# A change to a kernel

A Trainium2 kernel in raw Bass. Each change is traced through the code before it is run; then its result is given, and at the end why.

## The inputs

From the reference program:

~~~python
kernel_name = 'mk_vit_tower_cls_d1_tok_img256_r4_bac19c'
~~~

The reference program's inputs, by name, type and shape:

~~~text
x: float32 [8, 64, 128, 64]
cls_tok: float32 [1, 1, 64]
L0_tok_W: float32 [64, 1152]
L0_attn_WQ: float32 [64, 64]
L0_attn_WK: float32 [64, 64]
L0_attn_WV: float32 [64, 64]
L0_ffn_Wr: float32 [64, 8]
L0_ffn_br: float32 [8]
L0_ffn_W1: float32 [8, 64, 64]
L0_ffn_b1: float32 [8, 64]
L0_ffn_g1: float32 [8, 64]
L0_ffn_be1: float32 [8, 64]
L0_ffn_m1: float32 [8, 64]
L0_ffn_v1: float32 [8, 64]
L0_ffn_W2: float32 [8, 64, 64]
L0_ffn_b2: float32 [8, 64]
L0_ffn_g2: float32 [8, 64]
L0_ffn_be2: float32 [8, 64]
L0_ffn_m2: float32 [8, 64]
L0_ffn_v2: float32 [8, 64]
L0_ffn_Wo: float32 [8, 64, 64]
L0_ffn_bo: float32 [8, 64]
~~~

## The kernel

This version passes the check below. Parts that the changes do not touch are left out, as marked.

~~~python
from contextlib import ExitStack
import numpy as np
import concourse.bass as bass
from concourse import mybir
F32 = mybir.dt.float32
F32R = mybir.dt.float32r
ALU = mybir.AluOpType
ACT = mybir.ActivationFunctionType
AX = mybir.AxisListType.X
NB, C, T, V = 8, 64, 128, 64
D = 64
NTOK = 16
PATCH = 16
STEP = 8
S = V * NTOK
# ... lines 16 to 20 left out
NEXP, NPAIR = 8, 4
CH = 512
QG = 4
SCALE = 1.0 / np.sqrt(D)
# ... lines 25 to 36 left out
def tower(nc, x, cls_tok, tok_W, WQ, WK, WV, Wr, br, W1, b1, g1, be1, m1, v1,
# ... lines 38 to 45 left out
    with ctx:
        XW = sb("XW", [128, NPAIR * (S + 128)])
        X1 = sb("X1", [128, 4096])
        X = [x_[:, 0:4096].rearrange("p (j r v) -> p j r v", j=16, r=4) for x_ in (XW, X1)]
        WB = XW[:, 0:4096].rearrange("p (e s) -> p e s", e=NEXP)
        Z = sb("Z", [128, S])
# ... lines 52 to 58 left out
        bo2 = sb("bo2", [64, 2, D])
# ... lines 60 to 67 left out
        PT = [sb(f"PT{g}", [128, 4 * (g + 1), CH]) for g in range(2)]
        UT = sb("UT", [128, CH])
# ... lines 70 to 73 left out
        E2T = sb("E2T", [128, NB, CH])
        h1 = [h_.rearrange("p (c a s) -> p c a s", c=2, a=NPAIR)
              for h_ in (sb("h1", [128, 2 * NPAIR * CH])[:, :], X1[:, :])]
# ... lines 77 to 93 left out
        W1f = sb("W1f", [128, NEXP * D])
        W2f = sb("W2f", [128, NPAIR, D])
        Wof = sb("Wof", [128, NEXP, D])
        c2sel = sb("c2sel", [64, NEXP * 24])
# ... lines 98 to 104 left out
        s1, c1 = bn_s[:, 0, :], bn_c[:, 0, :]
# ... lines 106 to 129 left out
        dgs, s2B = Hs[:, 0:CH], Hs[:, CH:CH + NPAIR * D]
# ... lines 131 to 134 left out
        wT = EPs[:, 0:CH]
        wTc = EPs[0:NEXP, CH:CH + 128]
        e2tok = e232[:, :, :].rearrange("p (i c) d -> p c i d", c=2)
        O32 = [xc, xc2]
        t2 = [[PT[1][:, e, :] for e in range(NEXP)],
              [(EPs[:, CH * e:CH * e + CH] if e < 4 else t2b[:, e - 4, :]) for e in range(NEXP)]]
        yT = [UT, Z[:, 0:CH]]
        Sp = [pb(f"Sp{i}", [128, 2 * CH]) for i in range(2)]
# ... lines 143 to 149 stand in the diff
        ld_first, ld_w0, ld_w, ld_ffn, ld_bn, st_cls = (
            sem(n) for n in "ld_first ld_w0 ld_w ld_ffn ld_bn st_cls".split())
        ld_x = [sem(f"ld_x{q}") for q in range(2)]
        ld_xa = [sem(f"ld_xa{q}") for q in range(2)]
        eye2_done, turn_low, turn_high, turn_pad, wodd_ready, wevn_ready, odd_done = (
            sem(n) for n in "eye2_done turn_low turn_high turn_pad wodd_ready wevn_ready odd_done".split())
        y_ready, z_done, zt_ready, h_done = (
            sem(n) for n in "y_ready z_done zt_ready h_done".split())
# ... lines 158 to 163 left out
        s_ready, negm_done, exp_done, tri_done, p_done, pt_ready, pt_done = (
            sem(n) for n in "s_ready negm_done exp_done tri_done p_done pt_ready pt_done".split())
# ... lines 166 to 172 left out
        e2_done, facc_done, e2t_ready, e2t_done = (
            sem(n) for n in "e2_done facc_done e2t_ready e2t_done".split())
        passed_pool, passed_dve, passed_pe = (
            sem(n) for n in "passed_pool passed_dve passed_pe".split())
        l1_ready, h1_done, l2_ready, t_done = (
            sem(n) for n in "l1_ready h1_done l2_ready t_done".split())
        l3_ready, y_done, ysum_done, tr_ready, o_done, hw_done = (
            sem(n) for n in "l3_ready y_done ysum_done tr_ready o_done hw_done".split())
        oc_done = sem("oc_done")
        st_out = [sem(f"st_out{i}") for i in range(2)]
        once = {
            "pool_steps": """const_set const_set const_set const_set ag_z gwp_z bo_z wr_z u0_z pick_made pick_made pick_made c_var c_rstd bn_var bn_m bn_rstd bn_scale bn_ms bn_shift
                bn_c2z bn_diag bn_w2
                k_h1 k_h2 t_pvs k_var k_rstd t_varA t_rstdA t_varB t_rstdB c_t""".split(),
            "act_steps": """c_sq a_copied a_copied a_copied a_copied bn_Tc c_e0Tc
# ... lines 188 to 197 stand in the diff
        def nth(step, n):
            engine, = (steps for steps in once.values() if step in steps)
            return [0, *(place + 1 for place, name in enumerate(engine) if name == step)][max(n, 0)]
        def up_to_last(batches):
            return min(batches, NB) if isinstance(batches, int) else batches
        def at(value):
            return max(value, 0) if isinstance(value, int) else value
# ... lines 205 to 215 left out
        def l2_bank(b, p):
            if (b, p) == (0, 1):
                return yP[0]
# ... lines 219 to 223 left out
        def _(sp):
# ... lines 225 to 228 left out
            def load_first(b):
                src = x[b, :, :, :].rearrange("c (j h r) v -> c j h (r v)", h=2, r=4)
                for js, done in ((slice(0, 9), ld_xa[b]), (slice(9, 16), ld_x[b])):
# ... lines 232 to 243 left out
            for half in range(2):
                sp.dma_start(W1f[64 * half:64 * half + 64, :].rearrange("p (e h) -> p e h", e=NEXP),
                               W1.rearrange("e d h -> d e h")).then_inc(ld_ffn, 16)
            for half in range(2):
                sp.dma_start(W2f[64 * half:64 * half + 64, :, :],
                               W2.rearrange("(a s) h k -> s h a k", s=2)[half, :, :, :]).then_inc(ld_ffn, 16)
            sp.dma_start(Wof[0:64, :, :], Wo.rearrange("e h k -> h e k")).then_inc(ld_ffn, 16)
            for s in range(2):
                sp.dma_start(Wof[64:128, 1 - s:NEXP:2, :], Wo.rearrange("(a s) h k -> s h a k", s=2)[s, :, :, :]).then_inc(ld_ffn, 16)
            sp.wait_ge(pool_steps, nth("wr_z", 1))
            for c in range(2):
                sp.dma_start(WrB[64 * c:64 * c + 64, NEXP * c:NEXP * c + NEXP], Wr).then_inc(ld_ffn, 16)
            for c in range(2):
                sp.dma_start(bo2[NEXP * c:NEXP * c + NEXP, c, :], bo).then_inc(ld_ffn, 16)
            sp.dma_start(brB[:, :], br.rearrange("(a e) -> a e", a=1).to_broadcast([128, NEXP])).then_inc(ld_ffn, 16)
# ... lines 259 to 275 left out
        def _(pool):
# ... lines 277 to 283 left out
            pool.memset(bo2[:, :, :], 0.0).then_inc(pool_steps, 1)
# ... lines 285 to 383 left out
            def body(b, q, first=False, last=False, after_pairs=False):
                late, end = 1 if first else 0, 1 if last else 0
# ... lines 386 to 434 left out
            for name, half in (("A", slice(0, QG)), ("B", slice(QG, NT))):
                pool.wait_ge(dve_steps, nth("t_ss" + name, 1))
                pool.tensor_scalar(st2[:, 2, half], st2[:, 1, half], 1.0 / D, EPS_LN, ALU.mult, ALU.add).then_inc(pool_steps, 1)
                pool.wait_ge(pool_steps, nth("t_var" + name, 1))
                pool.tensor_tensor(st2[:, 3, half], st2[:, 2, half], cst[:, 8:8 + QG], ALU.pow).then_inc(pool_steps, 1)
            def resid(b, c):
                hb = Hb(b, QG * c, QG)
                pool.tensor_tensor(hb, hb, wob[:, QG * c:QG * c + QG, :], ALU.add).then_inc(hw_done, 1)
# ... lines 443 to 446 left out
            pool.tensor_tensor(h2c[:, :], h2c[:, :], wob[0:8, NT, :], ALU.add).then_inc(hw_done, 1)
# ... lines 448 to 451 left out
        def _(act):
            def copy(dst, src):
                return act.activation(dst, src, ACT.Copy)
# ... lines 455 to 461 left out
            copy(sumO[:, 0:4, :], Sp[0][:, 0:4 * D].rearrange("p (r d) -> p r d", d=D)).then_inc(odd_done, 1)
            copy(sumO[64:128, 4, :], Sp[0][64:128, 4 * D:5 * D]).then_inc(odd_done, 1)
            act.wait_ge(dve_steps, nth("c_cent", 1))
            act.activation(e0B[:, :], c1B[:, :], ACT.Square).then_inc(act_steps, 1)
            act.wait_ge(pe_steps, nth("a_ready", 1))
            for i in range(2):
                copy(A32[:, i, :], M1[:, 0:D]).then_inc(act_steps, 1)
            copy(AT32[:, :], M1[0:64, D:2 * D]).then_inc(act_steps, 1)
            copy(WVT[:, :], M1[:, 2 * D:3 * D]).then_inc(act_steps, 1)
            def z_copy(b):
                act.wait_ge(y_ready, at(b + 1))
                act.wait_ge(zt_ready, at(b))
                copy(Zv, M0[:, :].rearrange("p (n v) -> p v n", n=NTOK)).then_inc(z_done, 1)
            def h_copy(b):
                act.wait_ge(zt_ready, at(b + 1))
                copy(Hb(b).rearrange("p (c i) d -> p c i d", c=2), M0[:, :].rearrange("p (i c d) -> p c i d", c=2, d=D))\
                    .then_inc(h_done, 1)
# ... lines 479 to 481 left out
            def et_copy(b, q, bank=M1):
                act.wait_ge(et_ready, at(b + 1))
                copy(eT[q][:, :], bank[:, 0:CH]).then_inc(et_done, 1)
            def sr_copy(b, q, place_=PTp[1][:, 384:384 + 2 * NT]):
                act.wait_ge(sr_ready, at(b + 1))
                act.wait_ge(a0_done, at(2 * (b - 1)))
                act.activation(sr[q][:, :, :], place_.rearrange("p (t s) -> p t s", s=2), ACT.Copy,
                               scale=-SCALE).then_inc(sr_done, 1)
            def g_copies(b, q):
                act.wait_ge(g_ready, at(b + 1))
                copy(G[q][:, 0:CH], PTp[0][:, :]).then_inc(g0_done, 1)
                copy(G[q][:, CH:S], PTp[1][:, :]).then_inc(g1_done, 1)
            def g_copy(b, q, first=False):
                act.wait_ge(g_ready, at(b + 1))
                if first:
                    copy(G[q][:, 0:CH], M1[:, :]).then_inc(g0_done, 1)
                copy(G[q][:, CH:S], PTp[0][:, :]).then_inc(g1_done, 1)
                if not first:
                    copy(G[q][:, 0:CH], M1[:, :]).then_inc(g0_done, 1)
            def expo(b, q, t):
                act.wait_ge(negm_done, at(8 * b + t + 1))
                act.wait_ge(p_done, at(8 * b + t - 1))
                n = 128 * t
                act.activation(EP[:, t % 2, n:n + 128], W4[t % 4][:, n:n + 128], ACT.Exp, bias=negm[q][:, t:t + 1],
                               scale=-1.0).then_inc(exp_done, 1)
                if t > 0:
                    act.activation(EP[:, t % 2, 0:n], W4[t % 4][:, 0:n], ACT.Exp, bias=negm[q][:, t:t + 1],
                                   scale=-1.0).then_inc(left_done, 1)
            def pt_copy(b, t):
                for i, k0, n in chunks(t):
# ... lines 512 to 515 left out
                    copy(PT[g][:, k0:k0 + n, 128 * tq:128 * tq + 128],
                         PTp[i % 2][:, 0:128 * n].rearrange("p (k q) -> p k q", q=128)).then_inc(pt_done, 1)
            def u_copy(b, g):
                act.wait_ge(u_ready, at(2 * b + g + 1))
                act.wait_ge(o_ready, at(2 * b + g - 1))
                if g == 0:
                    act.wait_ge(pool_steps, nth("u0_z", 1))
                    copy(U2[0][0:64, :], M1[0:64, :]).then_inc(u_done, 1)
                    copy(U2[0][64:128, 128:CH], M1[64:128, 128:CH]).then_inc(u_done, 1)
                else:
                    copy(U2[1][:, :], M1[:, :]).then_inc(u_done, 1)
# ... lines 527 to 530 left out
                act.wait_ge(n2_cent, at(b + 1))
                act.wait_ge(e2t_ready, at(b))
                act.activation(e232[:, :, :], xc2[:, :, :], ACT.Square).then_inc(n2_sq, 1)
# ... lines 534 to 542 stand in the diff
            h_copy(0)
            act.wait_ge(pe_steps, nth("c_e0T", 1))
            copy(e0T[:, :], M1[0:64, 3 * D:3 * D + 128]).then_inc(act_steps, 1)
            ln1_sq(0, 0)
            act.wait_ge(pe_steps, nth("bn_rows", 1))
            copy(s2B, Q0[:, 0:NPAIR * D]).then_inc(act_steps, 1)
            act.wait_ge(pool_steps, nth("bn_c2z", 1))
            for s, c2 in enumerate((Q0, Q1)):
                act.activation(negc2[0:64, s:NEXP:2], c2[0:64, 256:260], ACT.Copy, scale=-1.0).then_inc(act_steps, 1)
                act.activation(negc2[64:128, 1 - s:NEXP:2], c2[64:128, 256:260], ACT.Copy, scale=-1.0).then_inc(act_steps, 1)
            for s, c2 in enumerate((Q0[0:64, 256:260], Q1[0:64, 256:260])):
                copy(c2sel[:, 25 * s + 8::50], c2).then_inc(act_steps, 1)
            et_copy(0, 0)
            g_copy(0, 0, first=True)
            act.wait_ge(pe_steps, nth("c_vec", 1))
            act.wait_ge(pool_steps, nth("ag_z", 1))
            for c in range(2):
                copy(agT[64 * c:64 * c + 64, 2 * c:2 * c + 2], Q0[64 * c:64 * c + 64, 384:386]).then_inc(act_steps, 1)
            copy(ag[:, :, :], Q0[:, 0:2 * D].rearrange("p (a d) -> p a d", a=2)).then_inc(act_steps, 1)
            copy(v0B[:, :], Q0[:, 2 * D:3 * D]).then_inc(act_steps, 1)
# ... lines 563 to 565 left out
            def pairs(b, q):
# ... lines 567 to 575 left out
                et_copy(b + 1, 1 - q, Sp[0])
# ... lines 577 to 588 left out
                pt_copy(b, 6)
                expo(b + 1, 1 - q, 0)
                pt_copy(b, 7)
# ... lines 592 to 597 stand in the diff
                    if t > 0:
# ... lines 599 to 604 stand in the diff
                        et_copy(b + 1, 1 - q)
                    if t == 4 + late and not last:
                        g_copy(b + 1, 1 - q)
                    if t == 7 and y_next:
                        z_copy(b + 2)
                    if t == 0 and after_pairs:
# ... lines 611 to 615 left out
                    if t == 7 and y_next:
# ... lines 617 to 619 left out
                    if t == late and not last and not after_pairs:
                        ln1_sq(b + 1, 1 - q)
                    if not first:
# ... lines 623 to 634 stand in the diff
                        if t == 7 and last:
                            class_exp(b, 1)
                            e2t_copy(b - 1, M0)
                        elif t == 7:
                            e2t_copy(b - 1, M1)
                    if t == 5:
# ... lines 641 to 659 stand in the diff
            ln1_sq(2, 0)
            with act.Fori(0, NB // 2 - 2) as j:
                pairs(2 * j + 1, 1)
                pairs(2 * j + 2, 0)
            pairs(NB - 3, 1)
            body(NB - 2, 0, y_next=False, after_pairs=True)
            body(NB - 1, 1, last=True, y_next=False)
# ... lines 667 to 670 left out
            act.wait_ge(pe_steps, nth("t_u46", 1))
            act.wait_ge(o_ready, 2 * NB - 2)
            copy(UT[:, 0:3 * 128], M1[:, 0:3 * 128]).then_inc(act_steps, 1)
            pt_copy(b, NT - 1)
            last_sq("A", slice(0, QG))
            act.wait_ge(pe_steps, nth("t_u7", 1))
            copy(UT[:, 3 * 128:CH], M0[:, 0:128]).then_inc(act_steps, 1)
            h1_half(0, 3, 0)
            act.wait_ge(pe_steps, nth("k_eT", 1))
            copy(e2cT[:, :], PTp[0][0:64, 128:136]).then_inc(act_steps, 1)
            copy(f64[:, :], PTp[0][0:64, 144:272]).then_inc(act_steps, 1)
            last_sq("B", slice(QG, NT))
            h1_half(0, 3, 1)
            h1_pair(1, 0)
            h1_pair(1, 1)
            e2t_copy(b, M1)
            h1_pair(1, 2)
            act.wait_ge(dve_steps, nth("q_sub", 1))
            act.activation(gl9[:, :, :], gl9[:, :, :], ACT.Exp).then_inc(act_steps, 1)
            h1_pair(1, 3)
            act.wait_ge(pe_steps, nth("q_wT", 1))
            copy(wT[:, 0:256], M0[:, 0:256]).then_inc(act_steps, 1)
# ... lines 693 to 699 stand in the diff
                copy(yT[b % 2][:, :], Q0 if b == NB - 1 else M1).then_inc(y_done, 1)
            act.wait_ge(pe_steps, nth("c_l3", 1))
            copy(yTc[:, :], M1[0:64, 128:136]).then_inc(act_steps, 1)
            h1_pair(2, 0)
            h1_pair(2, 1)
            for b in range(1, NB):
                y_copy(b - 1)
                for n in range(6 + 4 * b, min(10 + 4 * b, NPAIR * NB)):
                    h1_pair(n // NPAIR, n % NPAIR)
            y_copy(NB - 1)
        @block.vector
        def _(dve):
            dve.wait_ge(ld_first, 32)
            dve.tensor_tensor(eye2[:, :], ident[:, 0:D], ident[:, D:2 * D], ALU.add).then_inc(eye2_done, 1)
# ... lines 714 to 722 left out
            dve.tensor_scalar(c1B[:, :], c0B[:, :], st[:, 0, 0:1], None, ALU.add).then_inc(dve_steps, 1)
            dve.wait_ge(wevn_ready, 1)
            dve.wait_ge(odd_done, 2)
            sumE = Sp[0][:, CH:CH + 5 * D].rearrange("p (r d) -> p r d", d=D)
            dve.tensor_tensor(Wef[:, 0:4, 0, :], sumE[:, 0:4, :], sumO[:, 0:4, :], ALU.add).then_inc(dve_steps, 1)
# ... lines 728 to 733 left out
            def ln1_centre(b):
                dve.wait_ge(h_done, at(b + 1))
# ... lines 736 to 740 left out
                dve.tensor_tensor(xc[:, :, :], Hb(b), bc(st[:, 0, :], D), ALU.add).then_inc(n1_cent, 1)
# ... lines 742 to 754 left out
            def smax(b, q, t):
                dve.wait_ge(s_ready, at(8 * b + t + 1))
                dve.wait_ge(pt_ready, at(NCH * (b - 1) + 2 * t + 6 if t < 4 else NCH * b + t - 3))
                dve.tensor_scalar(W4[t % 4], Sp[t % 2][:, :], -SCALE, sr[q][:, place(t), 0:1], ALU.mult, ALU.min,
                                  accum_out=negm[q][:, t:t + 1]).then_inc(negm_done, 1)
            def mask(b, q, t):
# ... lines 761 to 764 left out
                dve.scalar_tensor_tensor(out=W4[t % 4][:, 0:n], in0=W4[t % 4][:, 0:n], scalar=0.0, in1=EP[:, t % 2, 0:n],
                                         op0=ALU.not_equal, op1=ALU.mult,
                                         accum_out=rsum[q][:, t:t + 1]).then_inc(p_done, 1)
            def class_arg(b, q, g):
                ts = slice(QG * g, QG * g + QG)
                dve.wait_ge(negm_done, at(8 * b + 4 * g + 4))
                dve.scalar_tensor_tensor(out=pz[:, 0, :], in0=sr[q][:, g:NT:2, 0], scalar=-1.0, in1=negm[q][:, ts],
                                         op0=ALU.mult, op1=ALU.add).then_inc(p0_arg, 1)
            def p0_rest(b, q, g):
# ... lines 774 to 778 left out
                dve.wait_ge(p_done, at(8 * b + 4 * g + 4))
                dve.scalar_tensor_tensor(out=pz[:, 3, :], in0=rsum[q][:, ts], scalar=EPS_SUM, in1=pz[:, 2, :],
                                         op0=ALU.add, op1=ALU.add).then_inc(tot_done, 1)
# ... lines 782 to 791 left out
            def ln2_centre(b):
# ... lines 793 to 798 left out
                dve.tensor_tensor(xc2[:, :, :], Hb(b), bc(st2[:, 0, :], D), ALU.add).then_inc(n2_cent, 1)
# ... lines 800 to 812 left out
            def class_max():
                dve.wait_ge(pe_steps, nth("k_r0T", 1))
                dve.tensor_reduce(clsS[:, 0:1], M0[0:8, 0:128], AX, ALU.min).then_inc(dve_steps, 1)
                dve.wait_ge(dve_steps, nth("k_max", 1))
                dve.tensor_scalar(clsS[:, 1:2], w00[0:8, 0:1], -SCALE, clsS[:, 0:1], ALU.mult, ALU.min).then_inc(dve_steps, 1)
                dve.wait_ge(dve_steps, nth("k_max2", 1))
                dve.scalar_tensor_tensor(out=clsS[:, 2:3], in0=w00[0:8, 0:1], scalar=SCALE, in1=clsS[:, 1:2],
                                         op0=ALU.mult, op1=ALU.add).then_inc(dve_steps, 1)
            def class_weight():
# ... lines 822 to 824 left out
                dve.wait_ge(dve_steps, nth("k_p0", 1))
                dve.tensor_scalar(clsS[:, 5:6], clsS[:, 4:5], EPS_SUM, None, ALU.add).then_inc(dve_steps, 1)
                dve.wait_ge(dve_steps, nth("k_tot", 1))
                dve.reciprocal(clsS[:, 5:6], clsS[:, 5:6]).then_inc(dve_steps, 1)
                dve.wait_ge(dve_steps, nth("k_rc", 1))
                dve.tensor_tensor(clsS[:, 6:7], clsS[:, 4:5], clsS[:, 5:6], ALU.mult).then_inc(dve_steps, 1)
            def class_centre():
                dve.wait_ge(pool_steps, nth("k_h2", 1))
                dve.reduce_sum(clsS[:, 7:8], h2c[:, :], AX).then_inc(dve_steps, 1)
                dve.wait_ge(dve_steps, nth("k_sum", 1))
                dve.tensor_scalar(clsS[:, 8:9], clsS[:, 7:8], -1.0 / D, None, ALU.mult).then_inc(dve_steps, 1)
                dve.wait_ge(dve_steps, nth("k_mean", 1))
                dve.tensor_scalar(ccx[:, :], h2c[:, :], clsS[:, 8:9], None, ALU.add).then_inc(dve_steps, 1)
# ... lines 838 to 870 left out
            def body(b, q, first=False, last=False, y_next=True, after_pairs=False):
                late, end = 1 if first else 0, 1 if last else 0
                for t in range(NT):
                    if t < NT - 1 and not (t == 0 and after_pairs):
# ... lines 875 to 877 left out
                    if not (t < 2 and after_pairs):
# ... lines 879 to 881 left out
                    if not last:
                        if t == late and not after_pairs:
                            ln1_centre(b + 1)
                        if t == (0 if after_pairs else 1 + late):
# ... lines 886 to 890 left out
                    if not first:
# ... lines 892 to 895 left out
                        if t == 2 + end:
                            o_norm(b - 1, 1)
                        if t == 3 + end:
                            ln2_centre(b - 1)
                        if t == 5 and not last:
                            ln2_ss(b - 1)
                    if t == 4:
# ... lines 903 to 912 stand in the diff
                        ln2_e(b - 1)
                    if last:
# ... lines 915 to 937 left out
            body(NB - 2, 0, y_next=False, after_pairs=True)
            body(NB - 1, 1, last=True, y_next=False)
            b = NB - 1
            p0_rest(b, 1, 1)
            def last_centre(name, half):
                dve.tensor_scalar(st2[:, 0, half], st2[:, 0, half], -1.0 / D, None, ALU.mult).then_inc(dve_steps, 1)
                dve.wait_ge(dve_steps, nth("t_mean" + name, 1))
                dve.tensor_tensor(xc2[:, half, :], Hb(b, half.start, QG), bc(st2[:, 0, half], D), ALU.add).then_inc(dve_steps, 1)
# ... lines 946 to 948 left out
            def last_add(t, o):
                dve.scalar_tensor_tensor(out=H[:, b, D * t:D * t + D], in0=o, scalar=pz[:, 3, t - QG:t - QG + 1],
                                         in1=H[:, b, D * t:D * t + D], op0=ALU.mult, op1=ALU.add,
# ... lines 952 to 961 left out
            dve.wait_ge(pe_steps, nth("t_o46", 1))
# ... lines 963 to 967 left out
            dve.wait_ge(pe_steps, nth("t_o7", 1))
# ... lines 969 to 972 left out
            dve.wait_ge(e2t_done, NB - 1)
            dve.wait_ge(facc_done, NB - 1)
            dve.tensor_tensor(facc[:, 0, :], facc[:, 0, :], E2T[:, b - 1, :], ALU.add).then_inc(facc_done, 1)
            dve.wait_ge(e2t_ready, NB - 1)
            last_e(0, A).then_inc(dve_steps, 1)
            dve.wait_ge(pe_steps, nth("c_l1", 1))
            dve.tensor_tensor(h1c[:, :, :], PTp[1][:, 352:384].rearrange("p (a n) -> p a n", n=8), bc(s1, 8), ALU.mult).then_inc(dve_steps, 1)
            dve.wait_ge(dve_steps, nth("c_hs", 1))
            dve.tensor_tensor(h1c[:, :, :], h1c[:, :, :], bc(c1, 8), ALU.add).then_inc(dve_steps, 1)
# ... lines 982 to 984 left out
            dve.wait_ge(pe_steps, nth("q_lf", 1))
            dve.scalar_tensor_tensor(out=gl9[:, :, :], in0=M0[:, 0:72].rearrange("p (t e) -> p t e", e=NEXP), scalar=1.0 / NB,
                                     in1=bct(brB[:, :], 9), op0=ALU.mult, op1=ALU.add).then_inc(dve_steps, 1)
            dve.wait_ge(pe_steps, nth("q_lg", 1))
            dve.wait_ge(dve_steps, nth("q_lga", 1))
            dve.scalar_tensor_tensor(out=gl9[:, 0:NT, :], in0=M0[:, 0:64].rearrange("p (t e) -> p t e", e=NEXP),
                                     scalar=1.0 / NB, in1=gl9[:, 0:NT, :], op0=ALU.mult, op1=ALU.add).then_inc(dve_steps, 1)
# ... lines 992 to 995 left out
            dve.wait_ge(pe_steps, nth("c_l2", 1))
# ... lines 997 to 1051 left out
        def _(pe):
            ON = dict(start=True, stop=True)
# ... lines 1054 to 1074 left out
            def y_part(b, n, j0):
# ... lines 1076 to 1080 left out
                for c in range(2):
                    vs = slice(32 * c, 32 * c + 32)
                    rows = slice(64 * c, 64 * c + 64)
# ... lines 1084 to 1122 left out
            def g_pair(b, q, late=0):
                pe.wait_ge(et_done, at(b + 1))
                pe.wait_ge(pt_done, at(NCH * (b - 1) + 3 + 2 * late))
                for c in range(2):
                    rows = slice(64 * c, 64 * c + 64)
# ... lines 1128 to 1140 left out
            def g_quarters(b, q):
# ... lines 1142 to 1144 left out
                for s in range(2):
                    for c in range(2):
                        rows = slice(64 * c, 64 * c + 64)
# ... lines 1148 to 1154 left out
            def score(b, q, t):
# ... lines 1156 to 1161 left out
                for s in range(2):
                    for c in range(2):
                        rows = slice(64 * c, 64 * c + 64)
# ... lines 1165 to 1197 left out
            def u_group(b, q, g, lo=0, hi=None, paired=False):
# ... lines 1199 to 1205 left out
                elif lo == 0:
# ... lines 1207 to 1210 left out
                    else:
                        pe.wait_ge(e2t_done, at(b))
# ... lines 1213 to 1225 left out
            def e2_turn(b, bank, paired=False):
                pe.wait_ge(e2_done, at(b + 1))
                if paired:
                    pe.wait_ge(negm_done, at(8 * (b + 2) + 1))
# ... lines 1230 to 1237 left out
            for row in (0, 64):
                pe.matmul(M1[row:row + 64, 0:D], qkv[:, 0, :], qkv[:, 1, :], **ON)
                ins = pe.matmul(M1[row:row + 64, 2 * D:3 * D], qkv[:, 2, :], ident[0:64, 0:64], **ON)
# ... lines 1241 to 1253 left out
            for s in range(2):
                pe.matmul(Q0[64 * s:64 * s + 64, 0:NPAIR * D], onesf[:, 0:64],
                          dgs.rearrange("p (a n) -> p a n", a=NPAIR)[:, :, 64 * s:64 * s + 64], **ON)
            for c in range(2):
                for s in range(2):
                    rows = slice(64 * s, 64 * s + 64)
                    ins = pe.matmul((Q0, Q1)[s][64 * c:64 * c + 64, 256:260], ident[rows, rows], bn_c[rows, 1, :], **ON)
# ... lines 1261 to 1267 left out
            for c in range(2):
                pe.matmul(Q0[64 * c:64 * c + 64, 384:385], AT32[:, :], e0T[:, 0:1], **ON)
            pe.matmul(Q0[:, 385:386], A32[0:64, :, :], e0T[:, 0:1], **ON)
            pe.matmul(Q0[:, 0:D], e0T[:, :], AT32[:, :], **ON)
            pe.matmul(Q0[:, D:2 * D], e0T[:, :], A32[0:64, 0, :], **ON)
            pe.matmul(Q0[:, 2 * D:3 * D], e0T[:, :], WVT[0:64, :], **ON).then_inc(pe_steps, 1)
            score(0, 0, 0)
            pe.wait_ge(act_steps, nth("c_ag", 2))
            sr_turn(0, 0)
            pe.wait_ge(act_steps, nth("c_vecc", 2))
# ... lines 1278 to 1303 stand in the diff
                    if t < NT - 2:
                        score(b, q, t + 2)
                    if t == 0 and first:
# ... lines 1307 to 1312 left out
                        if t >= NT - 2:
                            score(b + 1, 1 - q, t - (NT - 2))
                    if t == 1 and last:
# ... lines 1316 to 1327 stand in the diff
                        for n in ((), (0, 1) if first else (1,), (2, 3), (4,), (5,), (6,), (7,), ())[t]:
                            y_piece(b + 2, q, n)
                        if t == 7:
                            z_turn(b + 2)
                    if t == 3 + late and not last:
                        g_pair(b + 1, 1 - q, late)
                    if t == 4 + late:
# ... lines 1335 to 1355 stand in the diff
                        pe.wait_ge(h1_done, 2)
                        pe.transpose(M0[0:8, 0:128], r0min[:, :], ident[:, :]).then_inc(pe_steps, 1)
            def pairs(b, q, y_more=True):
# ... lines 1359 to 1387 left out
                p_turn(b, 7, paired=True)
                e2_turn(b - 1, Sp[0], paired=True)
# ... lines 1390 to 1395 stand in the diff
            y_piece(3, 1, 1)
            with pe.Fori(0, NB // 2 - 2) as j:
                pairs(2 * j + 1, 1)
                pairs(2 * j + 2, 0)
            pairs(NB - 3, 1, y_more=False)
            body(NB - 2, 0, y_next=False)
# ... lines 1402 to 1423 stand in the diff
                elif b == 0 and p == 1:
                    pe.wait_ge(dve_steps, nth("q_wbc", 1))
# ... lines 1426 to 1429 left out
                if (b, p) == (NB - 2, 3):
                    pe.wait_ge(h1_done, 8 * (NB - 1) + 6)
                pe.wait_ge(h1_done, at(8 * b + 2 * p + 2))
                for c in range(2):
                    for s in range(2):
                        rows = slice(64 * s, 64 * s + 64)
                        half = 64 * (1 - s if c else s)
                        ins = pe.matmul(l2_bank(b, p)[c][half:half + 64, :], W2f[rows, p, :], h1[b % 2][rows, c, p, :], **ON)
                        if s == 1:
                            ins.then_inc(l2_ready, 1)
            def layer3(b, j):
# ... lines 1441 to 1445 left out
                elif j == 0:
                    pe.wait_ge(h1_done, 8 * NB)
                pe.wait_ge(t_done, at(8 * b + 2 * j + 2))
                if b == NB - 1:
                    for c in range(2):
                        ins = pe.matmul(Q0[64 * c:64 * c + 64, :], Wof[:, 2 * j + c, :], t2[b % 2][2 * j + c],
                                        start=(j == 0), stop=(j == NPAIR - 1), skip_group_check=True)
                    ins.then_inc(l3_ready, 1)
                    return
                for c in range(2):
                    for h in range(2):
                        rows = slice(64 * h, 64 * h + 64)
                        ins = pe.matmul(yP[b // (NB - 1)][h][64 * c:64 * c + 64, :], Wof[rows, 2 * j + c, :], t2[b % 2][2 * j + c][rows, :],
                                        start=(j == 0), stop=(j == NPAIR - 1), skip_group_check=True)
                ins.then_inc(l3_ready, 1)
            def turn_out(b):
                if b < NB - 1:
                    pe.wait_ge(ysum_done, at(b + 1))
                else:
                    pe.wait_ge(y_done, at(b + 1))
                for i in range(QG):
                    ins = pe.transpose(yP[b // (NB - 1)][0][:, 128 * i:128 * i + 128], yT[b % 2][:, 128 * i:128 * i + 128], ident[:, :])
                ins.then_inc(tr_ready, 1)
            def weight_rows(i):
                if i < 2:
                    pe.wait_ge(h1_done, 14 + 2 * i)
                else:
                    pe.wait_ge(act_steps, nth("q_bcc", i - 1))
                for r in range(2):
                    rows = slice(64 * r, 64 * r + 64)
                    ins = pe.matmul(L1p[i % 2][r], pick[rows, i, :, :], wT[rows, :], **ON)
                ins.then_inc(pe_steps, 1)
            pe.wait_ge(act_steps, nth("t_u46c", 1))
            for i in range(3):
                ins = pe.matmul(M1[:, D * i:D * i + D], UT[:, 128 * i:128 * i + 128], WVT[:, :], **ON)
            ins.then_inc(pe_steps, 1)
            pe.wait_ge(pt_done, NCH * NB)
            pe.wait_ge(e2t_done, NB - 1)
            u_last(3, 3, M0, 0)
            layer1(0, 3)
            pe.wait_ge(dve_steps, nth("k_e2", 1))
            pe.transpose(PTp[0][0:64, 128:136], e2c[:, :], ident[0:8, 0:8])
            pe.matmul(PTp[0][0:64, 144:272], e2c[:, :], onesf[0:8, 0:128], **ON).then_inc(pe_steps, 1)
            pe.wait_ge(act_steps, nth("t_u7c", 1))
            pe.matmul(M0[:, 128:128 + D], UT[:, 3 * 128:CH], WVT[:, :], **ON).then_inc(pe_steps, 1)
            layer1(1, 0)
# ... lines 1492 to 1500 left out
            pe.matmul(M0[:, 64:72], f64[:, :], WrB[0:64, 0:NEXP], **ON).then_inc(pe_steps, 1)
            e2_turn(b, M1)
            layer1(1, 2)
            pe.wait_ge(e2t_done, at(NB))
# ... lines 1505 to 1509 left out
            for p in range(NPAIR):
                for s in range(2):
                    rows = slice(64 * s, 64 * s + 64)
# ... lines 1513 to 1520 left out
            pe.transpose(M0[0:NEXP, 256:384], gw9[:, NT, :], ident[:, :]).then_inc(pe_steps, 1)
# ... lines 1522 to 1527 left out
            pe.matmul(M1[:, 0:D], wTc[:, :], bo2[0:NEXP, 0, :], **ON).then_inc(pe_steps, 1)
# ... lines 1529 to 1588 left out
~~~

## The check

Each version is built for the chip and then run in the instruction-level simulator with its race detector on. The run must end, and the outputs must be finite and agree with the reference within bounds. A version can fail by a data race, a semaphore race, a deadlock, NaN or inf, wrong values, a read of memory that it has not written, or a refusal by the build. The simulator fills memory that was never written with NaN and refuses most reads of bytes that still belong to an earlier tile.

## Change 1, to the kernel above

~~~diff
--- before.py
+++ after.py
@@ -143,7 +143,7 @@
         PTp = [pb(f"PTp{i}", [128, CH]) for i in range(2)]
         MM = pb("MM", [128, 2 * CH])
         M0, M1 = MM[:, 0:CH], MM[:, CH:2 * CH]
-        L1p = [[Sp[i][:, CH * c:CH * c + CH] for c in range(2)] for i in range(2)]
+        L1p = [[Sp[i][:, CH * c:CH * c + CH] for c in range(2)] for i in (1, 0)]
         L2p = [[PTp[0][:, :], PTp[1][:, :]], L1p[0]]
         yP = [[M0, M1], L1p[1]]
         Q0, Q1 = L1p[1]
@@ -188,10 +188,10 @@
                 bn_row bn_neg bn_neg bn_neg bn_neg bn_c2 bn_c2 c_ag c_ag c_vecc c_vecc
                 k_exp k_sq t_u46c t_sqA t_u7c k_eTc q_cmc t_sqB q_exp q_wTa q_wTc q_bcc q_bcc q_bcc q_bcc c_y""".split(),
             "dve_steps": """c_sum c_mean c_cent wef_done wef_done wef_done c_ss c_e0 c_w00p c_w00
-                bn_bo k_max k_max2 k_neg k_p0 k_tot k_rc k_a0 k_sum k_mean k_cent bn_bo k_ss
+                bn_bo bn_bo k_max k_max2 k_neg k_p0 k_tot k_rc k_a0 k_sum k_mean k_cent k_ss
                 t_sumA t_meanA t_centA t_h46 t_h46 t_h46 t_ssA k_e2 t_h7 t_meanB t_centB t_ssB t_e c_hs c_ha c_h1
                 q_lga q_lgb q_mx q_sub c_m c_m q_sum q_rc q_w q_w q_wc q_wTd q_wbc""".split(),
-            "pe_steps": """a_ready bn_T c_e0T bn_rows c_vec q_bo k_r0T q_bo t_u46 t_o46 t_u7 k_eT t_o7 c_l1 q_lf q_lg c_l2
+            "pe_steps": """a_ready bn_T c_e0T bn_rows c_vec q_bo k_r0T t_u46 t_o46 t_u7 k_eT t_o7 c_l1 q_lf q_lg c_l2
                 q_wT q_bc q_wb q_bc q_bc q_bc c_l3 c_tr""".split(),
         }
         pool_steps, act_steps, dve_steps, pe_steps = (sem(engine) for engine in once)
@@ -534,9 +534,9 @@
             def e2t_copy(b, bank):
                 act.wait_ge(e2t_ready, at(b + 1))
                 copy(E2T[:, bass.ds(b, 1), :], bank[:, 0:CH].unsqueeze(1)).then_inc(e2t_done, 1)
-            def h1_first(p, c):
-                act.wait_ge(l1_ready, 2 * p + c + 1)
-                act.activation(h1[0][:, c, p, :], M0, ACT.Relu, bias=c1[:, p:p + 1], scale=s1[:, p:p + 1]).then_inc(h1_done, 1)
+            def h1_first(c):
+                act.wait_ge(l1_ready, c + 1)
+                act.activation(h1[0][:, c, 0, :], M0, ACT.Relu, bias=c1[:, 0:1], scale=s1[:, 0:1]).then_inc(h1_done, 1)
             z_copy(0)
             act.wait_ge(pe_steps, nth("bn_T", 1))
             copy(bn[:, :, :, :], M1[:, 320:360].rearrange("p (n l a) -> p n l a", n=5, l=2)).then_inc(act_steps, 1)
@@ -592,6 +592,14 @@
                 expo(b + 1, 1 - q, 1)
                 e2t_copy(b - 1, Sp[0])
                 ln1_sq(b + 2, q)
+            def h1_half(b, p, c):
+                act.wait_ge(l1_ready, at(8 * b + 2 * p + c + 1))
+                act.wait_ge(l2_ready, at(8 * (b - 1) + 2 * p - 6))
+                act.activation(h1[b % 2][:, c, p, :], L1p[p % 2][c], ACT.Relu, bias=c1[:, p:p + 1],
+                               scale=s1[:, p:p + 1]).then_inc(h1_done, 1)
+            def h1_pair(b, p):
+                h1_half(b, p, 0)
+                h1_half(b, p, 1)
             def body(b, q, first=False, last=False, y_next=True, after_pairs=False):
                 late, end = 1 if first else 0, 1 if last else 0
                 for t in range(NT):
@@ -599,6 +607,8 @@
                         pt_copy(b, t - 1)
                     elif not first and not after_pairs:
                         pt_copy(b - 1, NT - 1)
+                    if t == 6 and last:
+                        h1_half(0, 1, 1)
                     if t == 5 + late and not last:
                         sr_copy(b + 1, 1 - q)
                     if t == 3 + late and not last:
@@ -623,12 +633,12 @@
                         if t == 1:
                             class_exp(b - 1, 1)
                             u_copy(b - 1, 1)
-                        if t == 3 and not y_next:
-                            h1_first(end, 0)
+                        if t == 3 and not y_next and not last:
+                            h1_first(0)
                         if t == 4 + end:
                             ln2_sq(b - 1)
-                        if t == 4 and not y_next:
-                            h1_first(end, 1)
+                        if t == 4 and not y_next and not last:
+                            h1_first(1)
                         if t == 6 and last:
                             act.wait_ge(dve_steps, nth("k_cent", 1))
                             act.activation(e2c[:, :], ccx[:, :], ACT.Square).then_inc(act_steps, 1)
@@ -641,19 +651,14 @@
                         class_exp(b, 0)
                     if t == 5 + late:
                         u_copy(b, 0)
-                    if t in (5, 6) and last:
-                        h1_first(2, t - 5)
+                    if t == 5 and last:
+                        h1_half(0, 1, 0)
+                    if t == 6 and last:
+                        h1_half(0, 2, 0)
+                        h1_half(0, 2, 1)
                     if t == 3 and last:
                         act.wait_ge(dve_steps, nth("k_neg", 1))
                         act.activation(clsS[:, 3:4], clsS[:, 2:3], ACT.Exp).then_inc(act_steps, 1)
-            def h1_half(b, p, c):
-                act.wait_ge(l1_ready, at(8 * b + 2 * p + c + 1))
-                act.wait_ge(l2_ready, at(8 * (b - 1) + 2 * p - 6))
-                act.activation(h1[b % 2][:, c, p, :], L1p[p % 2][c], ACT.Relu, bias=c1[:, p:p + 1],
-                               scale=s1[:, p:p + 1]).then_inc(h1_done, 1)
-            def h1_pair(b, p):
-                h1_half(b, p, 0)
-                h1_half(b, p, 1)
             body(0, 0, first=True)
             pt_copy(0, NT - 1)
             expo(1, 1, 1)
@@ -693,7 +698,7 @@
             copy(wTc[:, :], M0[0:NEXP, 256:384]).then_inc(act_steps, 1)
             for i in range(NPAIR):
                 act.wait_ge(pe_steps, nth("q_bc", i + 1))
-                copy(WB[:, 2 * i:2 * i + 2, :], Sp[i % 2][:, :].rearrange("p (e s) -> p e s", e=2)).then_inc(act_steps, 1)
+                copy(WB[:, 2 * i:2 * i + 2, :], Sp[1 - i % 2][:, :].rearrange("p (e s) -> p e s", e=2)).then_inc(act_steps, 1)
             def y_copy(b):
                 act.wait_ge(l3_ready, at(4 * b + 4))
                 act.wait_ge(tr_ready, at(b - 1))
@@ -903,10 +908,11 @@
                         class_arg(b, q, 0)
                     if t == 5:
                         p0_rest(b, q, 0)
-                    if t == 6 and not y_next:
-                        dve.wait_ge(pe_steps, nth("q_bo", 1 + end))
-                        dve.tensor_tensor(bo2[0:2 * NEXP, end, :], M1[0:2 * NEXP, 4 * D:5 * D], bo2[0:2 * NEXP, end, :],
-                                          ALU.add).then_inc(dve_steps, 1)
+                    if t == 0 and after_pairs:
+                        dve.wait_ge(pe_steps, nth("q_bo", 1))
+                        for c in range(2):
+                            dve.tensor_tensor(bo2[0:2 * NEXP, c, :], M0[0:2 * NEXP, D * c:D * c + D], bo2[0:2 * NEXP, c, :],
+                                              ALU.add).then_inc(dve_steps, 1)
                     if t == 6 + late:
                         o_norm(b, 0)
                     if t == 6 and not first:
@@ -1278,26 +1284,42 @@
             score(0, 0, 1)
             for n in range(4, 8):
                 y_part(1, n, 8)
-            def bias_rows(c):
+            def bias_rows():
                 pe.wait_ge(ld_ffn, 16 * 12)
-                for e in range(NEXP):
-                    k = 24 * e + 8 - 8 * c
-                    ins = pe.matmul(M1[0:2 * NEXP, 4 * D:5 * D], c2sel[:, k:k + 16], Wof[0:64, e, :],
-                                    start=(e == 0), stop=(e == NEXP - 1))
+                pe.wait_ge(h_done, NB)
+                for c in range(2):
+                    for e in range(NEXP):
+                        k = 24 * e + 8 - 8 * c
+                        ins = pe.matmul(M0[0:2 * NEXP, D * c:D * c + D], c2sel[:, k:k + 16], Wof[0:64, e, :],
+                                        start=(e == 0), stop=(e == NEXP - 1))
                 ins.then_inc(pe_steps, 1)
-            def layer1_first(p, c):
-                if p == 0 and c == 0:
-                    pe.wait_ge(ld_ffn, 16 * 12)
+            def layer1_first(c):
+                if c == 0:
                     pe.wait_ge(e2t_done, 1)
-                    pe.wait_ge(h_done, NB)
+                    pe.wait_ge(dve_steps, nth("bn_bo", 2))
                 else:
-                    pe.wait_ge(h1_done, 2 * p + c)
-                if p == 1 and c == 0:
-                    pe.wait_ge(dve_steps, nth("k_max", 1))
+                    pe.wait_ge(h1_done, 1)
                 rows = slice(64 * c, 64 * c + 64)
                 for s in range(2):
-                    ins = pe.matmul(M0[64 * s:64 * s + 64, :], W1f[rows, 128 * p + 64 * s:128 * p + 64 * s + 64], E2T[rows, 0, :], **ON)
+                    ins = pe.matmul(M0[64 * s:64 * s + 64, :], W1f[rows, 64 * s:64 * s + 64], E2T[rows, 0, :], **ON)
                 ins.then_inc(l1_ready, 1)
+            def layer1(b, p):
+                pe.wait_ge(e2t_done, at(b + 1))
+                if b == 0 and p < 3:
+                    pe.wait_ge(negm_done, 8 * NB - 2 + p)
+                if (b, p) == (2, 0):
+                    pe.wait_ge(act_steps, nth("q_bcc", 3))
+                if (b, p) == (2, 1):
+                    pe.wait_ge(act_steps, nth("q_bcc", 4))
+                if b > 0 or p == 3:
+                    pe.wait_ge(h1_done, at(8 * b + 2 * p - 2))
+                for s in range(2):
+                    for c in range(2):
+                        rows = slice(64 * c, 64 * c + 64)
+                        ins = pe.matmul(L1p[p % 2][c][64 * s:64 * s + 64, :], W1f[rows, 128 * p + 64 * s:128 * p + 64 * s + 64],
+                                        E2T[rows, b, :], **ON)
+                        if s == 1:
+                            ins.then_inc(l1_ready, 1)
             def body(b, q, first=False, last=False, y_next=True):
                 late, end = 1 if first else 0, 1 if last else 0
                 for t in range(NT):
@@ -1316,12 +1338,16 @@
                         u_group(b - 1, 1 - q, 1, QG)
                     if t == 0 and y_next and not first:
                         y_piece(b + 2, q, 0)
+                    if t == 6 and last:
+                        layer1(0, 2)
                     p_turn(b, t, late)
                     if not first:
                         if t == 0:
                             u_group(b - 1, 1 - q, 1, 0, QG if last else 2 * QG)
                         if t == 1 + end:
                             o_group(b - 1, 1)
+                    if t == 5 and last:
+                        layer1(0, 1)
                     if t == 5 + late:
                         o_group(b, 0)
                     if y_next:
@@ -1335,21 +1361,14 @@
                         u_group(b, q, 0)
                     if t == 7 and not first and not last:
                         pe.wait_ge(ot_done, at(2 * b + 1))
-                        if not y_next:
-                            pe.wait_ge(dve_steps, nth("bn_bo", 1))
                         e2_turn(b - 1, M1)
-                    if t in (2, 3) and not y_next:
-                        layer1_first(end, t - 2)
-                    if t == 5 and not y_next:
-                        bias_rows(end)
-                    if t in (4, 5) and last:
-                        layer1_first(2, t - 4)
+                    if t in (2, 3) and not y_next and not last:
+                        layer1_first(t - 2)
                     if t == 6 and last:
-                        pe.wait_ge(h1_done, 6)
+                        pe.wait_ge(dve_steps, nth("k_max", 1))
                         e2_turn(b - 1, M0)
                         pe.wait_ge(pt_done, NCH * b + 10)
                         pe.wait_ge(ot_done, 2 * b + 1)
-                        pe.wait_ge(dve_steps, nth("bn_bo", 2))
                         u_last(0, 2, M1, 0)
                     if t == 1 and last:
                         pe.wait_ge(r0_done, at(NB))
@@ -1390,6 +1409,8 @@
                 if y_more:
                     y_piece(b + 3, 1 - q, 0)
                     y_piece(b + 3, 1 - q, 1)
+                else:
+                    bias_rows()
                 pe.wait_ge(e2t_done, at(b))
             body(0, 0, first=True)
             y_piece(3, 1, 0)
@@ -1402,22 +1423,6 @@
             body(NB - 1, 1, last=True, y_next=False)
             b = NB - 1
             pe.wait_ge(pool_steps, nth("bn_w2", 1))
-            def layer1(b, p):
-                pe.wait_ge(e2t_done, at(b + 1))
-                if b == 0 and p < 2:
-                    pe.wait_ge(p_done, at(8 * NB - 1 + p))
-                if (b, p) == (2, 0):
-                    pe.wait_ge(act_steps, nth("q_bcc", 3))
-                if (b, p) == (2, 1):
-                    pe.wait_ge(act_steps, nth("q_bcc", 4))
-                pe.wait_ge(h1_done, at(8 * b + 2 * p - 2))
-                for s in range(2):
-                    for c in range(2):
-                        rows = slice(64 * c, 64 * c + 64)
-                        ins = pe.matmul(L1p[p % 2][c][64 * s:64 * s + 64, :], W1f[rows, 128 * p + 64 * s:128 * p + 64 * s + 64],
-                                        E2T[rows, b, :], **ON)
-                        if s == 1:
-                            ins.then_inc(l1_ready, 1)
             def layer2(b, p):
                 if b == 0 and p == 0:
                     pe.wait_ge(dve_steps, nth("c_m", 2))
~~~

### Trace

1. Hunks in order.
 - `L1p` is built over `(1, 0)`: `L1p[0]` is the halves of `Sp[1]`, `L1p[1]` those of `Sp[0]`. `L2p[1]`, `yP[1]`, `Q0` and `Q1` follow by name.
 - `dve_steps`: both `bn_bo` stand before `k_max`. `pe_steps`: one `q_bo` instead of two.
 - ACT `h1_first(c)`: only p = 0, from M0.
 - ACT `h1_half`/`h1_pair` move above `body`; new calls in the last body for (0,1) and (0,2).
 - WB copy reads `Sp[1 - i % 2]`.
 - DVE: the two bo2 adds move to t = 0 with `after_pairs`, reading M0.
 - PE: `bias_rows` covers both c in M0; `layer1_first(c)` keeps p = 0; `layer1` moves up, waits on `negm_done`, and is called at t = 5 and t = 6 of the last body; `bias_rows()` goes at the end of `pairs` with `y_more=False`; some waits are removed.

2. The alias change. `L1p = [[Sp[i][:, CH * c:CH * c + CH] for c in range(2)] for i in (1, 0)]` gives `L1p[1] = [Sp[0][:, 0:512], Sp[0][:, 512:1024]]`. The line `Q0, Q1 = L1p[1]` is unchanged, so Q0 is now columns 0 to 511 of `Sp[0]`; before, it was the first half of `Sp[1]`. 512 fp32 are 2 KiB, one bank. Every prologue use of Q0 and Q1 has moved to `Sp[0]`. No prologue line in the diff is altered to match. The question is who else uses `Sp[0]` there.

3. The PE prologue issues the following.
 - The c_vec matmuls write `Q0[..., 384:386]`, `Q0[:, 0:D]`, `Q0[:, D:2 * D]` and `Q0[:, 2 * D:3 * D]`, the last with `.then_inc(pe_steps, 1)`.
 - Then comes `score(0, 0, 0)` with no printed wait in front of it.
 - Then `pe.wait_ge(act_steps, nth("c_ag", 2))`, `sr_turn(0, 0)`, `pe.wait_ge(act_steps, nth("c_vecc", 2))`, `score(0, 0, 1)`.

 Which bank does a score tile use? DVE's smax reads `Sp[t % 2][:, :]` after `s_ready`, so tile 0 lands in all of `Sp[0]` and tile 1 in all of `Sp[1]`.

4. The reader of Q0 on ACT. After `g_copy(0, 0, first=True)` it does `act.wait_ge(pe_steps, nth("c_vec", 1))` and then four copies: `agT` twice from `Q0[64 * c:64 * c + 64, 384:386]`, `ag` from `Q0[:, 0:2 * D]`, and `v0B` from `Q0[:, 2 * D:3 * D]`. They give c_ag 1, c_ag 2, c_vecc 1 and c_vecc 2. Before the change, `score(0, 0, 0)` wrote the other bank pair and the c_vecc wait stood just before the write of tile 1. Now tile 0 overwrites Q0 itself, before either PE wait.

5. Can something inside `score` hold it back? Its waits (lines 1156 to 1161) are left out. The data it needs includes G[0], which ACT's `g_copy(0, 0, first=True)` supplies through `g0_done`/`g1_done`. Those copies stand on ACT's queue before the c_vec wait, so a wait on them says nothing about the four later copies. A wait on `negm_done` for a previous owner of the bank is satisfied at zero for t = 0. `score` takes (b, q, t) and also serves the loop, while the c_ag and c_vecc waits stand in the prologue after this call; nothing printed puts a c_vecc wait into `score(0, 0, 0)`. TensorE matmuls issue in order, and the increment of c_vec releases ACT while PE goes straight on. The score matmuls and the ACT copies are therefore unordered on the same bank. The Trainium skill's PSUM page says a TensorE write and a ScalarE read on one bank and quadrant at once collide. Whichever wins, the detector has two unordered accesses: a write of `Sp[0]` and a read of Q0.

6. Other prologue use of `Sp[0]`. ACT copies `sumO` from `Sp[0][:, 0:4 * D]` and DVE reads `sumE = Sp[0][:, CH:CH + 5 * D]` for wef_done; both banks are now Q0 and Q1, written by the bn_rows matmuls. The PE waits before those matmuls (lines 1241 to 1253) are left out, so this second overlap stays undecided.

7. Layer 1 in the last body. `layer1(0, 1)` writes `L1p[1] = Sp[0]` after `negm_done` 8 * 8 - 2 + 1 = 63, that is, smax of tile 6, the last user of `Sp[0]`. `layer1(0, 2)` writes `Sp[1]` after 64, tile 7. The swap fits these waits. Then `layer1(0, 3)` on `Sp[0]` waits `h1_done` 0 + 6 - 2 = 4, the count after h1 of (0,1). ACT's order is (0,1,0), (0,1,1), (0,2,0), (0,2,1), with `l1_ready` 3, 4, 5, 6. All agree.

8. The tail banks. `weight_rows(0)` writes `L1p[0]`, which is `Sp[1]`; the WB copy for i = 0 reads `Sp[1 - 0]`. For i = 1 both are `Sp[0]`. `layer1(2, 0)` on `Sp[1]` waits q_bcc 3 (i = 2, `Sp[1]`), and `layer1(2, 1)` waits q_bcc 4. Consistent. In the last layer 3, `Q0` and `yP[1][0]` are still the same bank, and `turn_out(7)` waits `y_done` 8 before overwriting it.

9. The bias rows. They write M0 columns 0 to 127 after `h_done` NB, the ACT read of the last Zt/H turn in M0. DVE reads `M0[0:16, ...]` after q_bo 1, and `bo2[0:16]` has the same shape. `layer1_first(0)` waits bn_bo 2 before writing M0. One PE increment meets one `q_bo` entry; two DVE increments meet two `bn_bo` entries placed before `k_max`, which comes in the last body. The counts are right if the hidden `pairs` code does not call `body` with `after_pairs`; that part is not printed.

10. Removed waits. `bn_bo` guarded M1 because the bias rows lay at `M1[0:16, 256:320]`; they no longer do. `pe.wait_ge(h1_done, 6)` before `e2_turn(b - 1, M0)` guarded h1 reads of M0 for p = 1 and 2. Now M0's only layer-1 reads are p = 0 in the previous body, and `k_max`, the reader of `M0[0:8, 0:128]`, is waited for. The transpose into `M0[0:8, 0:128]` waits `h1_done` 2. These close.

11. Weighing. The tail and the last body agree with the swap, but the prologue does not: Q0 moved into the bank pair of score tile 0, while the wait protecting it stands in front of tile 1. The overlap comes early and on every schedule lacks an ordering edge among the printed lines. Wrong `ag` or `v0B` values could follow, but the detector should meet the unordered write first. No cycle of waits was found. The forecast is a data race between `score(0, 0, 0)` and the ACT copies from Q0, with the unprinted waits of `score` as the remaining doubt.

Verdict before the run: it fails with a data race (chance of passing: 7 in 100).

### Result

The version failed with a data race.

~~~text
PsumBankConflict: PSUM bank conflict (core 0): Activation READ(Sp0) and the earlier PE WRITE(Sp0) both use PSUM bank 0, partitions 0-31, and nothing orders them: the earlier instruction is PE instruction #111 and engine Activation is only synchronized with PE instructions through #110.
Prior Instruction I-2958 :  PE Matmult out=[dt.float32@Sp0_set:[[1024, 64], [1, 512]]] in=[dt.float32@eT0_set:[[512, 64], [1, 512]], dt.float32@G0_set:[[1024, 64], [1, 64]]] start_tensor_calc=True stop_tensor_calc=True tile_size=(64, 64) tile_position=(0, 0) 
Current Instruction I-749 : ACT Activation wait:S[pool_steps]>=5 out=[dt.float32@agT_set:[[4, 64], [1, 2]]] in=[dt.float32@Sp0_set+384:[[1024, 64], [1, 2]], 0, 1, 0] func=ActivationFunctionType.Copy  update:S[act_steps]++1
~~~

## Trying a fix

Steps 4 and 5 found this: PE #111, reading eT0 and G0, is `score(0, 0, 0)` writing Sp0; ACT's agT copy reads Sp0+384, ordered only through PE #110. The `c_vecc` wait must precede tile 0, covering all four `Q0` copies without moving the tail's banks.

~~~diff
--- before.py
+++ after.py
@@ -1278,8 +1278,7 @@
             pe.matmul(Q0[:, D:2 * D], e0T[:, :], A32[0:64, 0, :], **ON)
             pe.matmul(Q0[:, 2 * D:3 * D], e0T[:, :], WVT[0:64, :], **ON).then_inc(pe_steps, 1)
+            pe.wait_ge(act_steps, nth("c_vecc", 2))
             score(0, 0, 0)
-            pe.wait_ge(act_steps, nth("c_ag", 2))
             sr_turn(0, 0)
-            pe.wait_ge(act_steps, nth("c_vecc", 2))
             score(0, 0, 1)
             for n in range(4, 8):
~~~

ACT makes `agT`, `ag` and `v0B` in queue order, so the second `c_vecc` count covers every printed read of `Q0` and also the `c_ag` pair. Those copies need only `c_vec` and earlier work, so no cycle appears. The remaining risks are an unprinted DVE reader of `Q0` or `Q1`, the unprinted order in `pairs` around `bias_rows`, and a later fault in the moved layer 1 that this early stop hid. Chance of passing: 77 in 100.

The patched version passed the check.

The run confirms that the moved wait orders tile 0 after the copies, with no deadlock; the patched version was not run on a chip. It cures the fault and gives up the overlap of `score(0, 0, 0)` with those copies. It also holds `sr_turn(0, 0)` until the `c_vecc` copies, where the `c_ag` wait alone stood before; issuing `sr_turn(0, 0)` behind the `c_ag` wait and ahead of the `c_vecc` wait was not tried, and its body is left out. The forecast's "every printed read of `Q0`" is too wide: `y_copy` reads it in the tail, "Q0 if b == NB - 1 else M1".

## Why change 1 failed

The deciding rule, from the message and the Trainium skill's PSUM page, is that two engines on one bank and quadrant need an ordering. Before the change tile 0 used the other bank pair, and the `c_vecc` wait stood ahead of tile 1, the tile that overwrote Q0.

A chip could be harmed too: the page reports error 1004 and wrong read data if the accesses overlap, and a late ACT would copy score values (not run).

The trace in hindsight. The forecast was right. Steps 2 to 5 decided it.

Recounted: 63 and 64 for the layer-1 waits, 4 for `layer1(0, 3)`, `l1_ready` 3 to 6, and columns 256 to 320 all hold.

Step 5 rested partly on the unprinted waits of `score`; the message settles that none orders this read. Step 6 left open the sumO and sumE overlap: the patched version keeps Q0 and Q1 in `Sp[0]` and passed, so the check found those accesses ordered. Step 9's doubt over hidden `pairs` code is eased by the same pass, with the bias rows unchanged.

To carry over. When a change swaps the PSUM banks behind an alias list, follow every other name taken from that list to all of its uses, the prologue included, and check that the wait before the bank's next writer still stands in front of that write.
